# A change to a kernel

A Trainium2 kernel in raw Bass. Each change is traced through the code before it is run; then its result is given, and at the end why.

## The inputs

The reference program's inputs, by name, type and shape:

~~~text
L0_attn_x: float32 [16, 256, 256]
L0_attn_Wq_sem: float32 [256, 512]
L0_attn_Wk_sem: float32 [256, 128]
L0_attn_Wq_geo: float32 [256, 512]
L0_attn_Wk_geo: float32 [256, 128]
L0_attn_Wv: float32 [256, 256]
L0_attn_Wo: float32 [1024, 256]
L0_attn_logit_scale: float32 [16]
L0_ffn_w_router: float32 [256, 128]
L0_ffn_w_gate: float32 [256, 1024]
L0_ffn_w_up: float32 [256, 1024]
L0_ffn_w_down: float32 [128, 256]
L0_ffn_amplitudes: float32 [128, 8, 2]
L0_ffn_expert_scale: float32 [128]
L0_ffn_shared_w_gate: float32 [256, 256]
L0_ffn_shared_w_up: float32 [256, 256]
L0_ffn_shared_w_down: float32 [256, 256]
L0_c: float32 [16, 256]
L0_wmod: float32 [256, 1536]
~~~

## The kernel

This version passes the check below. Parts that the changes do not touch are left out, as marked.

~~~python
from contextlib import ExitStack
import concourse.bass as bass
from concourse import mybir
ALU = mybir.AluOpType
ACT = mybir.ActivationFunctionType
F32 = mybir.dt.float32
F32R = mybir.dt.float32r
BF16 = mybir.dt.bfloat16
X = mybir.AxisListType.X
P = 128
B, T, D = 16, 256, 256
NT = B * T // P
H, HKV, DH = 16, 4, 64
NP = 2
NK = P + NP
QC, KC, VC = H * DH, HKV * DH, HKV * DH
QKV = QC + KC + VC
NE, NB = 128, 8
NCH = 5
JH = H // HKV
Z_MAX, Z_ROW = 8, 14
LN_EPS, EPS = 1e-5, 1e-8
HIDE = -float(2 ** 30)
TAKEN = -3.0e38
C_ID = 0
C_COS1 = C_ID + P
C_SIN1 = C_COS1 + 32
C_COSL = C_SIN1 + 32
C_SINL = C_COSL + 32
C_ROT = C_SINL + 32
C_POOL0 = C_ROT + 64
C_POOL1 = C_POOL0 + 4
C_WS = C_POOL1 + 4
C_DI = C_WS + 64
C_DB = C_DI + 16
NTAB = C_DB + 8
A0, A1, A2, A3, AO, FM, FR = 0, 1, 2, 3, 4, 5, 6
def build(nc, x_in, wq_sem, wk_sem, wq_geo, wk_geo, wv, wo, logit_scale, w_router, w_gate, w_up,
          w_down, amplitudes, expert_scale, sw_gate, sw_up, sw_down, c_in, wmod, table, mask_in, out):
    gates_dram = nc.dram_tensor("gates", [B, 2, D], F32, kind="Internal").ap()
    rows_dram = nc.dram_tensor("rows", [3, B, D], F32, kind="Internal").ap()
    vw_dram = nc.dram_tensor("vw", [B, NP, H, D], F32, kind="Internal").ap()
    with ExitStack() as ctx:
        def sb(name, shape, dt=F32):
            return ctx.enter_context(nc.sbuf_tensor(name, shape, dt))
        def sem(name):
            return ctx.enter_context(nc.semaphore(name))
        ps = ctx.enter_context(nc.psum_tensor("ps", [P, 8, 512], F32))
        tab = sb("tab", [P, NTAB])
        ident = tab[:, C_ID:C_ID + P]
        rot_pool, pool1 = tab[:, C_ROT:C_ROT + 68], tab[:, C_POOL1:C_POOL1 + 4]
        x = sb("x", [P, NT, D])
        st = sb("st", [P, NT, 2])
        rs1 = sb("rs1", [P, NT])
        modT = sb("modT", [P, B, 8])
        wqkv_h = sb("wqkv_h", [P, 2, QKV], F32R)
        wqkv_l = sb("wqkv_l", [P, 2, QKV], F32R)
        wo_h = sb("wo_h", [P, 8, D], F32R)
        wo_l = sb("wo_l", [P, 8, D], F32R)
        wgu_h = sb("wgu_h", [P, 2, NCH, 512], F32R)
        wgu_l = sb("wgu_l", [P, 2, NCH, 512], F32R)
        wr_h = sb("wr_h", [P, 2, NE], F32R)
        wr_l = sb("wr_l", [P, 2, NE], F32R)
        wd_h = sb("wd_h", [P, 3, D], F32R)
        wd_l = sb("wd_l", [P, 3, D], F32R)
        mix = sb("mix", [P, NB])
        kpool = sb("kpool", [P, B, 2, NP])
        kpz_h = sb("kpz_h", [P, B, 2, 2, NP], F32R)
        kpz_l = sb("kpz_l", [P, B, 2, 2, NP], F32R)
        id16 = sb("id16", [P, P], BF16)
        mask16 = sb("mask16", [P, 2, NK], BF16)
        mhalf = sb("mhalf", [P, NT])
        probs = sb("probs", [P, H, NK])
        early = sb("early", [P, 1920])
        qk = early[:, 0:QC + KC].rearrange("p (h e) -> p h e", e=DH)
        rot1 = qk[:, :, 32:64]
        rot2 = early[:, 1280:1920].rearrange("p (h e) -> p h e", e=32)
        gate_a = sb("gate_a", [P, D])
        gate_f = sb("gate_f", [P, D])
        vwb = sb("vwb", [NP * H, D])
        mod_a = sb("mod_a", [P, 4])
        mod_f = sb("mod_f", [P, 4])
        xh = sb("xh", [P, D])
        hf = sb("hf", [P, 2, P])
        hh = sb("hh", [P, 2, P], F32R)
        hl = sb("hl", [P, 2, P], F32R)
        qT_h = sb("qT_h", [P, 8, P], F32R)
        qT_l = sb("qT_l", [P, 8, P], F32R)
        kT_h = sb("kT_h", [P, 2, 2, NK], F32R)
        kT_l = sb("kT_l", [P, 2, 2, NK], F32R)
        v_h = sb("v_h", [P, 2, 2, P], F32R)
        v_l = sb("v_l", [P, 2, 2, P], F32R)
        nmax = sb("nmax", [P, H])
        psums = sb("psums", [P, H])
        rinv = sb("rinv", [P, H])
        pT_h = sb("pT_h", [P, 2, 512], F32R)
        pT_l = sb("pT_l", [P, 2, 512], F32R)
        pp = sb("pp", [P, NP, H])
        ppT = sb("ppT", [NP * H, P])
        oT_h = sb("oT_h", [P, 8, P], F32R)
        oT_l = sb("oT_l", [P, 8, P], F32R)
        upd = sb("upd", [P, 2, D])
        first_upd = upd[:, 1, :]
        both = sb("both", [P, 2048])
        stage = [both[:, 1024 * i:1024 * i + 1024] for i in range(2)]
        th = [stage[0][:, 256 * i:256 * i + 256] for i in range(2)]
        act_g = [stage[0][:, 512 + 256 * i:768 + 256 * i] for i in range(2)]
        acc = stage[1][:, 0:256]
        mixed = [stage[1][:, 256 + 128 * i:384 + 128 * i] for i in range(2)]
        xh2 = stage[1][:, 512:768]
        hf2 = stage[1][:, 768:1024].rearrange("p (h n) -> p h n", h=2)
        prod = sb("prod", [P, 4, 256])
        shared2 = sb("shared", [P, 2, 256])
        shared = [shared2[:, u] for u in range(2)]
        bst = sb("bst", [P, 6])
        beat = sb("beat", [P, 2])
        leps = sb("leps", [P, 1])
        mv = sb("mv", [P, 2])
        veps = sb("veps", [P, 1])
        rs2 = sb("rs2", [P, 1])
        fh2, fl2 = sb("fh", [P, 2, 2, P], F32R), sb("fl", [P, 2, 2, P], F32R)
        fh, fl = [fh2[:, u] for u in range(2)], [fl2[:, u] for u in range(2)]
        lg = sb("lg", [P, NE])
        top8 = sb("top8", [P, 8])
        take = sb("take", [P, 8])
        nm = sb("nm", [P, 1])
        rest = sb("rest", [P, NE])
        ex = sb("ex", [P, NE])
        zsum = sb("zsum", [P, 1])
        s4 = sb("s4", [P, 1])
        den = sb("den", [P, 2])
        rn = sb("rn", [P, 1])
        coef = sb("coef", [P, NE])
        coefT = lg
        w8 = [sb(f"w8_{u}", [P, NB]) for u in range(2)]
        mT_h = sb("mT_h", [P, 3, P], F32R)
        mT_l = sb("mT_l", [P, 3, P], F32R)
        updf = sb("updf", [P, D])
        spare = probs[:].rearrange("p h k -> p (h k)")
        c_row = spare[0:B, 0:768].rearrange("p (a d) -> p a d", a=3)
        modrow = early[0:B, 0:6 * D]
# ... lines 142 to 147 left out
        amps = sb("amps", [P, 4])
        mask_f = upd[:].rearrange("p a d -> p (a d)")[:, 0:2 * NK]
        xh0 = [early[:, 512 * i:512 * i + 256] for i in range(2)]
        xh1 = [early[:, 512 * i + 256:512 * i + 512] for i in range(2)]
        mt = [early[:, 1024 + 136 * i:1160 + 136 * i].rearrange("p (h c) -> p h c", h=2) for i in range(2)]
        hpool = early[:, 1296:1424].rearrange("p (h r b) -> p h r b", h=2, r=4)
        hp_h, hp_l = [q[:, :, 64:64 + B].rearrange("p (h r) b -> p h r b", h=2) for q in (qT_h, qT_l)]
        ht = spare[:, 0:2048].rearrange("p (h c b i) -> p h c b i", h=2, c=4, b=B)
        ht_h = [oT_h[:].rearrange("p j n -> p (j n)"), oT_l[:].rearrange("p j n -> p (j n)")]
# ... lines 157 to 174 left out
        silu_a silu_row cT_ps cT_copied mod_ps modrow_done gate_fix modT_ps modT_done gates_st z_gate_ld
        lsc_exp lsc_done amp_d mix_done mask_done const_done q_scaled piece_hi piece_lo bn1 aggr1
        stats_done rs_var rs_done a_xh a_ps a_mt a_post ht_hi ht_lo a_kps a_diag a_spread a_kp_ps a_kp
        hp_hi hp_lo z_v_ps z_v_copied z_q_ps z_kp_ps z_chain z_exp z_row_ps z_rT z_rT_hi z_rT_lo z_vT_ps
        z_vT z_vT_hi z_vT_lo z_rows_ps z_rows z_rows_st z_vw_ps z_vw z_vw_st z_zero gate_a_ld gate_f_ld
        vw_ld row_ld xh_ready hT_ps hf_ready h_hi h_lo k_ps q_ps v_ps k_sem v_hi q_sem v_lo k_m q_m k_rot
        q_rot kT_ps qT_ps kpz kT_hi kT_lo qT_hi qT_lo s_ps nmax_ready exp_done rinv_ready p_ready pT_ps
        pT_hi pT_lo o_ps oT_hi_r oT_lo_r pp_ps ppT_ready y_ps upd_ready x_mid f_bn f_var f_veps f_rs f_xh
        f_hT_ps f_hf f_hi f_lo l_ps lg_ready top_ready nm_ready take_ready rest_ready ex_ready coef_ready
        den_ready rcp_ready cT2_ps cT2_ready w_ps w8_ready gu_ps th_ready ag_ready chunk_done mix_sum
        mixed_ready m_ps mT_hi_r mT_lo_r d_ps updf_ready x_done out_st""".split()
        S = {n: sem(n) for n in names}
        block = ctx.enter_context(nc.Block())
        def d_rows(ap):
            return ap.rearrange("(h p) n -> p h n", p=P)
        def halves(stg):
            return stg[:].rearrange("p (h n) -> p h n", h=2)
        wo_rows = wo.rearrange("(t s j e) n -> s t e j n", t=2, s=2, j=JH)
        PIECES = ["m0", "m1", "m2", "kv", "qs", "qg", "o0", "o1", "rd", "g0", "u0", "g1", "u1", "sh"]
        SPLIT = PIECES[3:]
        LOADS = {"kv": 3, "o0": 2, "o1": 2, "rd": 3, "sh": 2}
        def loads_to(i):
            return 16 * sum(LOADS.get(p, 1) for p in PIECES[i % 2:i + 1:2])
# ... lines 198 to 232 left out
        def beside(v):
            return v[:].rearrange("p t s (g e) -> p t (s g) e", e=DH)[:, :, 0:4:3, :]
        def real(n):
            return not isinstance(n, int) or 0 <= n < NT
        @block.sync
        def _(sp):
            sp.dma_start(c_row[:, 0, :], c_in).then_inc(S["c_ld"], 16)
            sp.dma_start(tab[:], table).then_inc(S["tab_ld"], 16)
            sp.dma_start(mask_f, mask_in).then_inc(S["mask_ld"], 16)
            sp.dma_start(lsc[:, 0, :], logit_scale.rearrange("(a h) -> a h", a=1).to_broadcast([P, H])
                         ).then_inc(S["small_ld"], 16)
# ... lines 244 to 277 left out
            def load_x(q):
                sp.dma_start(x[:, 8 * q:8 * q + 8, :], x_tiles[:, 8 * q:8 * q + 8, :]).then_inc(S[f"x_ld{q}"], 16)
# ... lines 280 to 299 left out
            def load_values(b):
                sp.dma_start(vwb[:], vw_dram[b].rearrange("k h n -> (k h) n")).then_inc(S["vw_ld"], 16)
            def load_updates(b):
                sp.dma_start(gate_a[:], gates_dram[b, 0:1, :].to_broadcast([P, D])).then_inc(S["gate_a_ld"], 16)
                for k, (lo, hi) in enumerate(((0, 63), (63, 127), (127, 128))):
                    sp.dma_start(first_upd[lo:hi], rows_dram[k, bass.ds(b, 1), :].to_broadcast([hi - lo, D])
                                 ).then_inc(S["row_ld"], 16)
            def load_gate_f(f):
                sp.dma_start(gate_f[:], gates_dram[f, 1:2, :].to_broadcast([P, D])).then_inc(S["gate_f_ld"], 16)
            def store(f):
                for u in range(2):
                    sp.wait_ge(S["x_done"], 2 * f + u + 2)
                    sp.dma_start(out[f, P * u:P * u + P, :], x[:, 2 * f + u, :]).then_inc(S["out_st"], 16)
# ... lines 313 to 333 left out
        def _(gp):
            gp.memset(leps[:], LN_EPS)
            gp.memset(mhalf[:], -0.5).then_inc(S["const_done"], 1)
            def inverse_std(q):
                c = slice(8 * q, 8 * q + 8)
                gp.wait_ge(S["stats_done"], 2 * q + 2)
                gp.tensor_scalar(rs1[:, c], st[:, c, 1], LN_EPS, None, ALU.add).then_inc(S["rs_var"], 1)
                gp.wait_ge(S["rs_var"], q + 1)
                gp.tensor_tensor(rs1[:, c], rs1[:, c], mhalf[:, c], ALU.pow).then_inc(S["rs_done"], 1)
# ... lines 343 to 362 left out
            def keys_and_queries(b):
                gp.wait_ge(S["k_m"], b + 1)
                gp.tensor_tensor(rot1[:, H:], rot1[:, H:], rot2[:, H:], ALU.add).then_inc(S["k_rot"], 1)
                gp.wait_ge(S["q_m"], b + 1)
                gp.tensor_tensor(rot1[:, 0:H], rot1[:, 0:H], rot2[:, 0:H], ALU.add).then_inc(S["q_rot"], 1)
            def normalise(b, t):
                gp.wait_ge(S["rinv_ready"], 2 * b + t + 1)
                scale = rinv[:, 8 * t:8 * t + 8].unsqueeze(2)
                gp.tensor_tensor(pp[:, :, 8 * t:8 * t + 8].rearrange("p k h -> p h k"),
                                 probs[:, 8 * t:8 * t + 8, P:NK], scale.to_broadcast([P, 8, NP]), ALU.mult)
                gp.tensor_tensor(probs[:, 8 * t:8 * t + 8, 0:P], probs[:, 8 * t:8 * t + 8, 0:P],
                                 scale.to_broadcast([P, 8, P]), ALU.mult).then_inc(S["p_ready"], 1)
            def ln2(n):
                gp.wait_ge(S["f_var"], n + 1)
                gp.tensor_tensor(veps[:], mv[:, 1:2], leps[:], ALU.add).then_inc(S["f_veps"], 1)
                gp.wait_ge(S["f_veps"], n + 1)
                gp.tensor_tensor(rs2[:], veps[:], mhalf[:, 0:1], ALU.pow).then_inc(S["f_rs"], 1)
            def mix_sum(n, u, k):
                gp.wait_ge(S["chunk_done"], NCH * n + k + 1 + 2)
                if k == 2:
                    if not (isinstance(n, int) and n == 0):
                        gp.wait_ge(S["mixed_ready"], n)
                    gp.tensor_tensor(acc, prod[:, 0, :], prod[:, 1, :], ALU.add).then_inc(S["mix_sum"], 1)
                else:
                    gp.wait_ge(S["mix_sum"], 3 * n + k - 2)
                    gp.tensor_tensor(acc, acc, prod[:, k - 1, :], ALU.add).then_inc(S["mix_sum"], 1)
                if k == 4:
                    gp.wait_ge(S["mix_sum"], 3 * n + 3)
# ... lines 391 to 423 left out
        def _(pe):
            def mm3(out_, lh, ll, rh, rl, start, stop, **kw):
                pe.matmul(out_, lh, rh, start=start, stop=False, **kw)
                pe.matmul(out_, lh, rl, start=False, stop=False, **kw)
                return pe.matmul(out_, ll, rh, start=False, stop=stop, **kw)
# ... lines 429 to 446 left out
            with pe.Fori(0, B // 2) as i:
                for p in range(2):
                    pe.wait_ge(S["a_xh"], 2 * i + p + 1)
                    for h in range(2):
                        o = ps[:, p, P * h:P * h + 68]
                        pe.matmul(o, xh0[p][:, P * h:P * h + P], rot_pool, start=True, stop=False,
                                  skip_group_check=True)
                        ins = pe.matmul(o[:, 64:68], xh1[p][:, P * h:P * h + P], pool1, start=False, stop=True,
                                        skip_group_check=True)
                    ins.then_inc(S["a_ps"], 1)
            pe.wait_ge(S["hp_lo"], 1)
            pe.wait_ge(S["piece_lo"], 3)
            for t in range(2):
                for h in range(2):
                    c = QC + P * t
                    mm3(ps[:, 4, 64 + 32 * t:96 + 32 * t], wqkv_h[:, h, c:c + P], wqkv_l[:, h, c:c + P],
                        hp_h[:, h, 0:2, :], hp_l[:, h, 0:2, :], h == 0, h == 1)
            for k, r in enumerate((3, 0, 1)):
                for h in range(2):
                    ins = mm3(ps[0:B, k // 2, 256 * (k % 2):256 * (k % 2) + 256], hp_h[:, h, r, :], hp_l[:, h, r, :],
                              wqkv_h[:, h, QC + KC:QKV], wqkv_l[:, h, QC + KC:QKV], h == 0, h == 1)
            ins.then_inc(S["z_v_ps"], 1)
            for t in range(2):
                for h in range(2):
                    ins = mm3(ps[0:B, 2 + t, :], hp_h[:, h, 2, :], hp_l[:, h, 2, :],
                              wqkv_h[:, h, 512 * t:512 * t + 512], wqkv_l[:, h, 512 * t:512 * t + 512],
                              h == 0, h == 1)
# ... lines 474 to 477 left out
            for a in range(2):
                for u in range(2):
                    for k in range(NP):
                        c = B * 16 * (NP * a + k) + P * u
                        for h in range(2):
                            ins = mm3(ps[:, 6 + a, P * (NP * u + k):P * (NP * u + k) + P], ht_h[h][:, c:c + P],
                                      ht_l[h][:, c:c + P], wk[0][:, h], wk[1][:, h], h == 0, h == 1)
            ins.then_inc(S["a_kps"], 1)
            def z_rows_T():
                pe.wait_ge(S["z_v_copied"], 1)
                for r in range(2):
                    for t in range(2):
                        ins = pe.transpose(ps[:, 6, 16 * (2 * r + t):16 * (2 * r + t) + 16],
                                           vrow[r][:, P * t:P * t + P], ident[0:B, 0:B])
                pe.wait_ge(S["z_chain"], Z_ROW)
                for j in range(8):
                    ins = pe.transpose(ps[:, 6, 64 + 16 * j:80 + 16 * j],
                                       tmpq[:, 2 * j:2 * j + 2, :], ident[0:B, 0:B])
                ins.then_inc(S["z_row_ps"], 1)
            def z_rows():
                pe.wait_ge(S["z_rT_lo"], 1)
                pe.wait_ge(S["z_vw"], 15)
                for j in range(8):
                    ins = mm3(ps[0:48, 7, 0:D], rT_h[:, j, :], rT_l[:, j, :], wo_h[:, j, :], wo_l[:, j, :],
                              j == 0, j == 7)
                ins.then_inc(S["z_rows_ps"], 1)
            def z_vw(p):
                j, s = p // 2, p % 2
                if p == 0:
                    pe.wait_ge(S["z_vT_lo"], 1)
                    pe.wait_ge(S["piece_lo"], 5)
                if p == 1:
                    pe.wait_ge(S["z_rT"], 1)
                if p >= 3:
                    pe.wait_ge(S["z_vw"], p - 2)
                r = slice(64 * s, 64 * s + 64)
                mm3(ps[0:NP * B, 5 + p % 3, 0:D], vT_h[r, j // 4, :], vT_l[r, j // 4, :], wo_h[r, j, :], wo_l[r, j, :],
                    True, True).then_inc(S["z_vw_ps"], 1)
            def to_features(b):
                pe.wait_ge(S["xh_ready"], b + 1)
                for h in range(2):
                    ins = pe.transpose(ps[:, A3, P * h:P * h + P], xh[:, P * h:P * h + P], ident)
                ins.then_inc(S["hT_ps"], 1)
            def project(b):
                pe.wait_ge(S["h_lo"], b + 1)
                if not (isinstance(b, int) and b == 0):
                    pe.wait_ge(S["exp_done"], 8 * b)
                for bank, lo, n in ((A2, QC, KC), (A0, 0, 512), (A1, 512, 512)):
                    for h in range(2):
                        ins = mm3(ps[:, bank, 0:n], hh[:, h, :], hl[:, h, :], wqkv_h[:, h, lo:lo + n],
                                  wqkv_l[:, h, lo:lo + n], h == 0, h == 1)
                    if bank == A2:
                        ins.then_inc(S["k_ps"], 1)
                ins.then_inc(S["q_ps"], 1)
            def project_v(b):
                if not (isinstance(b, int) and b == 0):
                    pe.wait_ge(S["pT_lo"], 4 * b)
                for h in range(2):
                    ins = mm3(ps[:, A3, 256:512], hh[:, h, :], hl[:, h, :], wqkv_h[:, h, QC + KC:QKV],
                              wqkv_l[:, h, QC + KC:QKV], h == 0, h == 1)
                ins.then_inc(S["v_ps"], 1)
            def keys_T(b):
                pe.wait_ge(S["k_rot"], b + 1)
                for t in range(2):
                    ins = pe.transpose(ps[:, A2, P * t:P * t + P], qk[:, H + 2 * t:H + 2 * t + 2, :], ident)
                ins.then_inc(S["kT_ps"], 1)
            def queries_T(b):
                pe.wait_ge(S["q_rot"], b + 1)
                for t in range(2):
                    for j in range(4):
                        p = 8 * t + 2 * j
                        ins = pe.transpose(ps[:, A0 + t, P * j:P * j + P], qk[:, p:p + 2, :], ident)
                    ins.then_inc(S["qT_ps"], 1)
            def scores(b, g):
                if g == 0:
                    pe.wait_ge(S["kT_lo"], b + 1)
                    pe.wait_ge(S["qT_lo"], 2 * b + 2)
                if g >= 3:
                    pe.wait_ge(S["exp_done"], 8 * b + g - 2)
                o = ps[:, A0 + g % 3, 0:2 * NK].rearrange("p (s k) -> p s k", k=NK)
                pe.matmul(o, id16[:], mask16[:], start=True, stop=False)
                mm3(o, qT_h[:, g, :], qT_l[:, g, :], kT_h[:, g // 4], kT_l[:, g // 4], False, True
                    ).then_inc(S["s_ps"], 1)
            def probs_T(b, t, s, more=True):
                n = 4 * b + 2 * t + s
                if s == 0:
                    pe.wait_ge(S["p_ready"], 2 * b + t + 1)
                if t == 0 and s == 0:
                    pe.wait_ge(S["v_lo"], b + 1)
                    if more:
                        pe.wait_ge(S["hf_ready"], b + 2)
                if t or s:
                    pe.wait_ge(S["pT_lo"], n)
                for j in range(4):
                    ins = pe.transpose(ps[:, A3, P * j:P * j + P], probs[:, 8 * t + 2 * j + s, 0:P], ident)
                ins.then_inc(S["pT_ps"], 1)
            def values(b, t):
                if t:
                    pe.wait_ge(S["oT_lo_r"], 2 * b + 1)
                for s in range(2):
                    pe.wait_ge(S["pT_lo"], 4 * b + 2 * t + s + 1)
                    ins = mm3(ps[:, AO, :], v_h[:, t, s, :], v_l[:, t, s, :], pT_h[:, s, :], pT_l[:, s, :],
                              s == 0, s == 1)
                ins.then_inc(S["o_ps"], 1)
            def pooled_T(b):
                pe.wait_ge(S["p_ready"], 2 * b + 2)
                pe.wait_ge(S["oT_lo_r"], 2 * b + 2)
                pe.transpose(ps[0:NP * H, AO, 256:384], pp[:].rearrange("p k h -> p (k h)"), ident
                             ).then_inc(S["pp_ps"], 1)
            def project_out(b):
                pe.wait_ge(S["oT_lo_r"], 2 * b + 2)
                pe.wait_ge(S["ppT_ready"], b + 1)
                pe.wait_ge(S["vw_ld"], 16 * b + 16)
                pe.matmul(ps[:, AO, 0:D], ppT[:], vwb[:], start=True, stop=False)
                for j in range(8):
                    ins = mm3(ps[:, AO, 0:D], oT_h[:, j, :], oT_l[:, j, :], wo_h[:, j, :], wo_l[:, j, :],
                              False, j == 7)
                ins.then_inc(S["y_ps"], 1)
            def f_features(n, u):
                pe.wait_ge(S["f_xh"], n + 1)
                if not (isinstance(n, int) and n == 0):
                    pe.wait_ge(S["w8_ready"], n)
                for h in range(2):
                    ins = pe.transpose(ps[:, FM, P * h:P * h + P], xh2[:, P * h:P * h + P], ident)
                ins.then_inc(S["f_hT_ps"], 1)
            def f_inner_T(n, u):
                pe.wait_ge(S["mixed_ready"], n + 1)
                if real(n + 2):
                    pe.wait_ge(S["f_hf"], n + 3)
                elif n == NT - 2:
                    pe.wait_ge(S["w8_ready"], NT)
                else:
                    pe.wait_ge(S["x_done"], NT)
                pe.transpose(ps[:, FM, 0:P], mixed[u], ident)
                for h in range(2):
                    ins = pe.transpose(ps[:, FM, P * (h + 1):P * (h + 2)], shared[u][:, P * h:P * h + P], ident)
                ins.then_inc(S["m_ps"], 1)
            def f_logits(n, u):
                pe.wait_ge(S["f_lo"], n + 1)
                if real(n - 2):
                    pe.wait_ge(S["mT_lo_r"], n - 1)
                for h in range(2):
                    ins = mm3(ps[:, FM, 256:384], fh[u][:, h, :], fl[u][:, h, :], wr_h[:, h, :], wr_l[:, h, :],
                              h == 0, h == 1)
                ins.then_inc(S["l_ps"], 1)
            def f_down(n):
                pe.wait_ge(S["mT_lo_r"], n + 1)
                if real(n + 2):
                    pe.wait_ge(S["top_ready"], n + 3)
                for k in range(3):
                    ins = mm3(ps[:, FM, 0:D], mT_h[:, k, :], mT_l[:, k, :], wd_h[:, k, :], wd_l[:, k, :],
                              k == 0, k == 2)
                ins.then_inc(S["d_ps"], 1)
            def f_coefT(n):
                pe.wait_ge(S["coef_ready"], n + 1)
                if real(n - 2):
                    pe.wait_ge(S["x_done"], n)
                pe.transpose(ps[:, FM, 384:512], coef[:], ident).then_inc(S["cT2_ps"], 1)
            def f_weights(n):
                pe.wait_ge(S["cT2_ready"], n + 1)
                pe.matmul(ps[:, FM, 0:NB], coefT[:], mix[:], start=True, stop=True).then_inc(S["w_ps"], 1)
            def f_chunk(n, u, k):
                bank = FR + (k + u) % 2
                pe.wait_ge(S["chunk_done"], NCH * n + k + 1)
                if k == 0:
                    pe.wait_ge(S["f_lo"], n + 1)
                for h in range(2):
                    ins = mm3(ps[:, bank, :], fh[u][:, h, :], fl[u][:, h, :], wgu_h[:, h, k, :],
                              wgu_l[:, h, k, :], h == 0, h == 1)
                ins.then_inc(S["gu_ps"], 1)
# ... lines 648 to 783 left out
            project_v(0)
            pe.wait_ge(S["mask_done"], 1)
            pe.wait_ge(S["z_zero"], 2)
            pe.wait_ge(S["mix_done"], 1)
# ... lines 788 to 793 left out
            body(B, False, False)
            body(B + 1, False, False)
        @block.scalar
        def _(act):
            act.wait_ge(S["small_ld"], 48)
            act.activation(lsc[:, 1, :], lsc[:, 0, :], ACT.Exp).then_inc(S["lsc_exp"], 1)
            act.wait_ge(S["c_ld"], 16)
            act.activation(c_row[:, 1, :], c_row[:, 0, :], ACT.Tanh, scale=0.5).then_inc(S["silu_t"], 1)
            for n in range(3):
                act.wait_ge(S["mod_ps"], n + 1)
                act.copy(modrow[:, 512 * n:512 * n + 512], ps[0:B, n, :]).then_inc(S["mod_ld"], 1)
            def split(i):
                name = SPLIT[i]
                if name in ("qs", "qg"):
                    act.wait_ge(S["q_scaled"], 1 + ("qs", "qg").index(name))
                else:
                    act.wait_ge(S[f"stage_ld{(i + 3) % 2}"], loads_to(i + 3))
                views = split_views(name, stage[(i + 3) % 2])
                for k, (src, hi, lo) in enumerate(views):
                    ins = act.copy(hi, src)
                    if k == len(views) - 1:
                        ins.then_inc(S["piece_hi"], 1)
# ... lines 816 to 820 left out
            def z_exp():
                act.wait_ge(S["z_chain"], Z_MAX)
                act.activation(sm127[:, 2:4, :], sm127[:, 0:2, :], ACT.Exp).then_inc(S["z_exp"], 1)
            def z_vw(p):
                act.wait_ge(S["z_vw_ps"], p + 1)
                if p == 8:
                    act.wait_ge(S["z_vw_st"], 32)
                act.copy(vws[:, p % 8, :], ps[0:NP * B, 5 + p % 3, 0:D]).then_inc(S["z_vw"], 1)
            def hidden(b):
                act.wait_ge(S["hT_ps"], b + 1)
                for h in range(2):
                    ins = act.activation(hf[:, h, :], ps[:, A3, P * h:P * h + P], ACT.Identity,
                                         bias=mod_a[:, 2 + h:3 + h], scale=mod_a[:, h:h + 1])
                ins.then_inc(S["hf_ready"], 1)
                act.wait_ge(S["hf_ready"], b + 1)
                act.copy(hh[:], hf[:]).then_inc(S["h_hi"], 1)
            def semantic_k(b):
                act.wait_ge(S["k_ps"], b + 1)
                act.copy(qk[:, H:, 0:32], ps[:, A2, 0:KC].rearrange("p (g e) -> p g e", e=DH)[:, :, 0:32]
                         ).then_inc(S["k_sem"], 1)
            def split_v(b):
                act.wait_ge(S["v_ps"], b + 1)
                act.copy(beside(v_h), ps[:, A3, 256:512].rearrange("p (t s e) -> p t s e", t=2, s=2)
                         ).then_inc(S["v_hi"], 1)
            def semantic_q(b):
                act.wait_ge(S["q_ps"], b + 1)
                act.copy(qk[:, 0:H, 0:32], ps[:, A0:A0 + 2, :].rearrange("p a (h e) -> p (a h) e", e=DH)[:, :, 0:32]
                         ).then_inc(S["q_sem"], 1)
            def split_k(b):
                act.wait_ge(S["kT_ps"], b + 1)
                for s in range(2):
                    r = slice(64 * s, 64 * s + 64)
                    ins = act.copy(kT_h[r, :, s, 0:P], ps[r, A2, 0:256].rearrange("p (t k) -> p t k", t=2))
                ins.then_inc(S["kT_hi"], 1)
            def split_q(b):
                for t in range(2):
                    act.wait_ge(S["qT_ps"], 2 * b + t + 1)
                    act.copy(qT_h[:, 4 * t:4 * t + 4, :], ps[:, A0 + t, :].rearrange("p (j k) -> p j k", j=4)
                             ).then_inc(S["qT_hi"], 1)
            def exps(b, g):
                act.wait_ge(S["nmax_ready"], 8 * b + g + 1)
                for s in range(2):
                    h = 2 * g + s
                    ins = act.activation(probs[:, h, :], ps[:, A0 + g % 3, NK * s:NK * s + NK], ACT.Exp,
                                         bias=nmax[:, h:h + 1], accum_out=psums[:, h:h + 1])
                ins.then_inc(S["exp_done"], 1)
            def split_probs(b, t, s):
                act.wait_ge(S["pT_ps"], 4 * b + 2 * t + s + 1)
                act.copy(pT_h[:, s, :], ps[:, A3, :]).then_inc(S["pT_hi"], 1)
            def split_out(b, t):
                act.wait_ge(S["o_ps"], 2 * b + t + 1)
                act.copy(oT_h[:, 4 * t:4 * t + 4, :], ps[:, AO, :].rearrange("p (j k) -> p j k", j=4)
                         ).then_inc(S["oT_hi_r"], 1)
            def pooled(b):
                act.wait_ge(S["pp_ps"], b + 1)
                act.copy(ppT[:], ps[0:NP * H, AO, 256:384]).then_inc(S["ppT_ready"], 1)
            def f_hidden(n, u):
                act.wait_ge(S["f_hT_ps"], n + 1)
                for h in range(2):
                    ins = act.activation(hf2[:, h, :], ps[:, FM, P * h:P * h + P], ACT.Identity,
                                         bias=mod_f[:, 2 + h:3 + h], scale=mod_f[:, h:h + 1])
                ins.then_inc(S["f_hf"], 1)
                act.wait_ge(S["f_hf"], n + 1)
                act.copy(fh[u][:], hf2).then_inc(S["f_hi"], 1)
            def f_route(n):
                act.wait_ge(S["nm_ready"], n + 1)
                act.activation(ex[:], lg[:], ACT.Exp, bias=nm[:, 0:1], accum_out=zsum[:]).then_inc(S["ex_ready"], 1)
            def f_coefT(n):
                act.wait_ge(S["cT2_ps"], n + 1)
                act.copy(coefT[:], ps[:, FM, 384:512]).then_inc(S["cT2_ready"], 1)
            def f_tanh(n, u, k):
                act.wait_ge(S["gu_ps"], NCH * n + k + 1)
                act.activation(th[(k + u) % 2], ps[:, FR + (k + u) % 2, 0:256], ACT.Tanh, scale=0.5
                               ).then_inc(S["th_ready"], 1)
            def f_inner(n):
                act.wait_ge(S["m_ps"], n + 1)
                act.copy(mT_h[:], ps[:, FM, 0:384].rearrange("p (k n) -> p k n", k=3)).then_inc(S["mT_hi_r"], 1)
# ... lines 898 to 1000 left out
            split_v(0)
            body(0, True, True)
            act.wait_ge(S["z_vw_st"], 64)
            body(1, True, True)
            with act.Fori(2, B - 1) as b:
                body(b, True, True)
            body(B - 1, True, False)
            body(B, False, False)
            body(B + 1, False, False)
        @block.vector
        def _(ve):
            cs1, sn1 = tab[:, C_COS1:C_COS1 + 32], tab[:, C_SIN1:C_SIN1 + 32]
            def carrier(s, value):
                ve.wait_ge(s, value)
                ve.tensor_copy(beat[:, 1:2], beat[:, 0:1])
            def over_heads(ap, n):
                return ap.unsqueeze(1).to_broadcast([ap.shape[0], n, ap.shape[1]])
            def rotate_products(m1, m2, src, cs, sn, n):
                ve.tensor_tensor(m1, src[:, :, 32:64], over_heads(cs, n), ALU.mult)
                ve.tensor_tensor(m2[:, :, 0:16], src[:, :, 48:64], over_heads(sn[:, 0:16], n), ALU.mult)
                return ve.tensor_tensor(m2[:, :, 16:32], src[:, :, 32:48], over_heads(sn[:, 16:32], n), ALU.mult)
            def statistics(q):
                ve.wait_ge(S[f"x_ld{q}"], 16)
                with ve.Fori(2 * q, 2 * q + 2) as i:
                    for u in range(4):
                        ins = ve.bn_stats(bst4[:, u, :], x[:, 4 * i + u, :])
                    ins.then_inc(S["bn1"], 1)
                    carrier(S["bn1"], i + 1)
                    for u in range(4):
                        ins = ve.bn_aggr(mv4[:, u, :], bst4[:, u, :])
                    ins.then_inc(S["aggr1"], 1)
                    ve.wait_ge(S["aggr1"], i + 1)
                    ve.tensor_scalar(st[:, bass.ds(4 * i, 4), :], mv4[:], 1.0, None, ALU.mult
                                     ).then_inc(S["stats_done"], 1)
            ve.wait_ge(S["silu_t"], 1)
            ve.scalar_tensor_tensor(c_row[:, 1, :], c_row[:, 1, :], 1.0, c_row[:, 0, :], ALU.add, ALU.mult
                                    ).then_inc(S["silu_a"], 1)
            ve.wait_ge(S["silu_a"], 1)
            ve.tensor_scalar(c_row[:, 2, :], c_row[:, 1, :], 0.5, None, ALU.mult).then_inc(S["silu_row"], 1)
            ve.wait_ge(S["cT_ps"], 1)
            ve.tensor_copy(cT[:], ps[:, AO, 0:32].rearrange("p (h b) -> p h b", h=2)).then_inc(S["cT_copied"], 1)
            ve.wait_ge(S["mask_ld"], 16)
            ve.tensor_copy(mask16[:], mask_f.rearrange("p (a k) -> p a k", a=2))
            ve.wait_ge(S["tab_ld"], 16)
            ve.tensor_copy(id16[:], ident).then_inc(S["mask_done"], 1)
            ve.memset(take[:], TAKEN)
            ve.memset(beat[:], 0.0)
            ve.memset(den[:], 0.0).then_inc(S["chunk_done"], 2)
            ve.memset(rn[:], 0.0).then_inc(S["x_done"], 1)
            ve.wait_ge(S["lsc_exp"], 1)
            ve.tensor_scalar(lsc[:, 0, :], lsc[:, 1, :], 32.0 ** -0.5, None, ALU.mult).then_inc(S["lsc_done"], 1)
            ve.wait_ge(S["small_ld"], 48)
            ve.tensor_tensor(amp[:], amp[:], amp[:], ALU.mult).then_inc(S["amp_d"], 1)
            ve.wait_ge(S["amp_d"], 1)
            ve.tensor_tensor(ampp[:], amp[:, :, 0], amp[:, :, 1], ALU.add).then_inc(S["amp_d"], 1)
            ve.wait_ge(S["amp_d"], 2)
            ve.tensor_reduce(amps[:, 0:1], ampp[:], X, ALU.add).then_inc(S["amp_d"], 1)
            ve.wait_ge(S["amp_d"], 3)
            ve.tensor_scalar(amps[:, 1:2], amps[:, 0:1], EPS, None, ALU.add).then_inc(S["amp_d"], 1)
            ve.wait_ge(S["amp_d"], 4)
            ve.reciprocal(amps[:, 3:4], amps[:, 1:2]).then_inc(S["amp_d"], 1)
            ve.wait_ge(S["amp_d"], 5)
            ve.tensor_scalar(mix[:], ampp[:], amps[:, 3:4], amps[:, 2:3], ALU.mult, ALU.mult
                             ).then_inc(S["mix_done"], 1)
            for q in range(2):
                statistics(q)
            ve.wait_ge(S["mod_ld"], 3)
            gates = modrow.rearrange("p (a k d) -> p a k d", a=2, k=3)[:, :, 2, :]
            ups = modrow.rearrange("p (a k d) -> p a k d", a=2, k=3)[:, :, 1, :]
            g_sign, g_neg = upd[0:B], prod[0:B, 0:2, :]
            ve.tensor_scalar(ups, ups, 1.0, None, ALU.add).then_inc(S["modrow_done"], 4)
            ve.wait_ge(S["mask_done"], 1)
            ve.tensor_scalar(g_sign, gates, 0.0, 2.0, ALU.is_ge, ALU.mult).then_inc(S["gate_fix"], 1)
            ve.wait_ge(S["gate_fix"], 1)
            ve.tensor_scalar(g_neg, gates, -1.0, None, ALU.mult).then_inc(S["gate_fix"], 1)
            ve.wait_ge(S["gate_fix"], 2)
            ve.tensor_tensor(gates, gates, g_neg, ALU.max).then_inc(S["gate_fix"], 1)
            ve.wait_ge(S["gate_fix"], 3)
            ve.tensor_scalar(gates, gates, 0.25, None, ALU.max).then_inc(S["gate_fix"], 1)
            ve.wait_ge(S["gate_fix"], 4)
            ve.scalar_tensor_tensor(gates, g_sign, -1.0, gates, ALU.add, ALU.mult).then_inc(S["gate_fix"], 1)
            ve.wait_ge(S["modT_ps"], 1)
            ve.tensor_copy(modT[:], ps[:, AO, 32:160].rearrange("p (k b) -> p b k", k=8)).then_inc(S["modT_done"], 1)
# ... lines 1084 to 1087 left out
            ve.wait_ge(S["z_zero"], 1)
            for k in (kT_h, kT_l):
                for s in range(2):
                    r = slice(64 - 64 * s, 128 - 64 * s)
# ... lines 1092 to 1100 left out
            def first_norm(b, p):
                for u, dst in ((0, xh0[p]), (1, xh1[p])):
                    ins = ve.tensor_scalar(dst, x[:, 2 * b + u, :], st[:, 2 * b + u, 0:1],
                                           rs1[:, bass.ds(2 * b + u, 1)], ALU.subtract, ALU.mult)
                ins.then_inc(S["a_xh"], 1)
            def first_scaled(b, p):
                ve.wait_ge(S["a_ps"], b + 1)
                if not (isinstance(b, int) and b < 2):
                    ve.wait_ge(S["a_post"], b - 1)
                ve.tensor_tensor(mt[p], ps[:, p, 0:2 * P].rearrange("p (h c) -> p h c", h=2)[:, :, 0:68],
                                 modT[:, b, 0:2].unsqueeze(2).to_broadcast([P, 2, 68]), ALU.mult
                                 ).then_inc(S["a_mt"], 1)
            def first_shifted(b, p):
                ve.wait_ge(S["a_mt"], b + 1)
                for h in range(2):
                    shift = modT[:, b, 2 + h:3 + h]
                    ve.tensor_scalar(hpool[:, h, :, b], mt[p][:, h, 64:68], shift, None, ALU.add)
                    ins = ve.scalar_tensor_tensor(ht[:, h, :, b, :],
                                                  tab[:, C_WS:C_WS + 64].rearrange("p (c i) -> p c i", i=16), shift,
                                                  mt[p][:, h, 0:64].rearrange("p (c i) -> p c i", i=16),
                                                  ALU.mult, ALU.add)
                ins.then_inc(S["a_post"], 1)
# ... lines 1123 to 1143 left out
            def link(ins):
                z[0] += 1
                ins.then_inc(S["z_chain"], 1)
                ve.wait_ge(S["z_chain"], z[0])
            def z_scores(k):
                for t in range(2):
                    kk = kprow[:, k, P * t:P * t + P].unsqueeze(1).to_broadcast([B, 4, P])
                    q4 = q127[:, 8 * t:8 * t + 8, :].rearrange("p (j s) e -> p j (s e)", j=4)
                    d4 = dots[:, 8 * t:8 * t + 8, :].rearrange("p (j s) e -> p j (s e)", j=4)
                    ins = ve.tensor_tensor(d4, q4, kk, ALU.mult)
                link(ins)
                link(ve.tensor_reduce(s127[:, k, :], dots, X, ALU.add))
            def z_max():
                link(ve.tensor_tensor(sm127[:, 4, :], s127[:, 0, :], s127[:, 1, :], ALU.max))
                for k in range(NP):
                    ins = ve.tensor_tensor(sm127[:, k, :], s127[:, k, :], sm127[:, 4, :], ALU.subtract)
                link(ins)
                assert z[0] == Z_MAX
            def z_probs():
                ve.wait_ge(S["z_exp"], 1)
                link(ve.tensor_tensor(sm127[:, 4, :], sm127[:, 2, :], sm127[:, 3, :], ALU.add))
                link(ve.reciprocal(sm127[:, 5, :], sm127[:, 4, :]))
                for k in range(NP):
                    ins = ve.tensor_tensor(s127[:, k, :], sm127[:, 2 + k, :], sm127[:, 5, :], ALU.mult)
                link(ins)
            def z_weigh(k):
                for t in range(2):
                    dst = (dots, tmpq)[k][:, 8 * t:8 * t + 8, :].rearrange("p (j s) e -> p j s e", j=4)
                    vv = vrow[1 + k][:, P * t:P * t + P].rearrange("p (s e) -> p s e", s=2).unsqueeze(1)
                    pp = s127[:, k, 8 * t:8 * t + 8].rearrange("p (j s) -> p j s", j=4).unsqueeze(3)
                    ins = ve.tensor_tensor(dst, vv.to_broadcast([B, 4, 2, DH]), pp.to_broadcast([B, 4, 2, DH]),
                                           ALU.mult)
                link(ins)
            def z_row():
                link(ve.tensor_tensor(tmpq, tmpq, dots, ALU.add))
                assert z[0] == Z_ROW
            def z_split():
# ... lines 1181 to 1193 left out
            def z_rows():
                ve.wait_ge(S["z_rows_ps"], 1)
                ve.wait_ge(S["z_gate_ld"], 48)
                ve.tensor_tensor(rows_sb, ps[0:48, 7, 0:D], gate_a[0:48], ALU.mult).then_inc(S["z_rows"], 1)
            def normed(b):
                ve.tensor_scalar(mod_a[:], modT[:, b, 0:4], 1.0, None, ALU.mult)
                ve.tensor_scalar(xh[:], x[:, 2 * b + 1, :], st[:, 2 * b + 1, 0:1], rs1[:, bass.ds(2 * b + 1, 1)],
                                 ALU.subtract, ALU.mult).then_inc(S["xh_ready"], 1)
            def split_h(b):
                ve.wait_ge(S["h_hi"], b + 1)
                ve.tensor_tensor(hl[:], hf[:], hh[:].bitcast(F32), ALU.subtract).then_inc(S["h_lo"], 1)
            def rotate_k(b):
                ve.wait_ge(S["k_sem"], b + 1)
                rotate_products(rot1[:, H:], rot2[:, H:], ps[:, A2, 0:KC].rearrange("p (g e) -> p g e", e=DH),
                                cs1, sn1, HKV).then_inc(S["k_m"], 1)
            def split_v(b):
                ve.wait_ge(S["v_hi"], b + 1)
                ve.tensor_tensor(beside(v_l), ps[:, A3, 256:512].rearrange("p (t s e) -> p t s e", t=2, s=2),
                                 beside(v_h).bitcast(F32), ALU.subtract).then_inc(S["v_lo"], 1)
            def rotate_q(b):
                ve.wait_ge(S["q_sem"], b + 1)
                rotate_products(rot1[:, 0:H], rot2[:, 0:H],
                                ps[:, A0:A0 + 2, :].rearrange("p a (h e) -> p (a h) e", e=DH),
                                cs1, sn1, H).then_inc(S["q_m"], 1)
            def split_k(b):
                ve.wait_ge(S["kT_hi"], b + 1)
                for s in range(2):
                    r = slice(64 * s, 64 * s + 64)
                    ins = ve.tensor_tensor(kT_l[r, :, s, 0:P], ps[r, A2, 0:256].rearrange("p (t k) -> p t k", t=2),
                                           kT_h[r, :, s, 0:P].bitcast(F32), ALU.subtract)
                ve.tensor_scalar(kT_h[:, :, :, P:NK], kpz_h[:, b], 1.0, None, ALU.mult)
                ve.tensor_scalar(kT_l[:, :, :, P:NK], kpz_l[:, b], 1.0, None, ALU.mult).then_inc(S["kT_lo"], 1)
            def split_q(b):
                for t in range(2):
                    ve.wait_ge(S["qT_hi"], 2 * b + t + 1)
                    ve.tensor_tensor(qT_l[:, 4 * t:4 * t + 4, :], ps[:, A0 + t, :].rearrange("p (j k) -> p j k", j=4),
                                     qT_h[:, 4 * t:4 * t + 4, :].bitcast(F32), ALU.subtract
                                     ).then_inc(S["qT_lo"], 1)
            def maxima(b, g):
                ve.wait_ge(S["s_ps"], 8 * b + g + 1)
                ve.tensor_reduce(nmax[:, 2 * g:2 * g + 2],
                                 ps[:, A0 + g % 3, 0:2 * NK].rearrange("p (s k) -> p s k", k=NK), X, ALU.max,
                                 negate=True).then_inc(S["nmax_ready"], 1)
            def inverse_sums(b, t):
                ve.wait_ge(S["exp_done"], 8 * b + 4 * t + 4)
                ve.reciprocal(rinv[:, 8 * t:8 * t + 8], psums[:, 8 * t:8 * t + 8]).then_inc(S["rinv_ready"], 1)
            def split_probs(b, t, s):
                ve.wait_ge(S["pT_hi"], 4 * b + 2 * t + s + 1)
                ve.tensor_tensor(pT_l[:, s, :], ps[:, A3, :], pT_h[:, s, :].bitcast(F32), ALU.subtract
                                 ).then_inc(S["pT_lo"], 1)
            def split_out(b, t):
                ve.wait_ge(S["oT_hi_r"], 2 * b + t + 1)
                ve.tensor_tensor(oT_l[:, 4 * t:4 * t + 4, :], ps[:, AO, :].rearrange("p (j k) -> p j k", j=4),
                                 oT_h[:, 4 * t:4 * t + 4, :].bitcast(F32), ALU.subtract
                                 ).then_inc(S["oT_lo_r"], 1)
            def add_first(b):
                ve.wait_ge(S["row_ld"], 48 * b + 48)
                ve.tensor_tensor(x[:, 2 * b, :], x[:, 2 * b, :], first_upd, ALU.add)
            def add_attention(b):
                ve.wait_ge(S["gate_a_ld"], 16 * b + 16)
                ve.wait_ge(S["y_ps"], b + 1)
                ve.tensor_tensor(upd[:, 0, :], ps[:, AO, 0:D], gate_a[:], ALU.mult).then_inc(S["upd_ready"], 1)
                ve.wait_ge(S["upd_ready"], b + 1)
                ve.tensor_tensor(x[:, 2 * b + 1, :], x[:, 2 * b + 1, :], upd[:, 0, :], ALU.add
                                 ).then_inc(S["x_mid"], 1)
            def f_norm(n, f, u):
                if u == 0:
                    ve.wait_ge(S["x_mid"], f + 1)
                    ve.tensor_scalar(mod_f[:], modT[:, f, 4:8], 1.0, None, ALU.mult)
                ve.bn_stats(bst[:], x[:, n, :]).then_inc(S["f_bn"], 1)
                carrier(S["f_bn"], n + 1)
                ve.bn_aggr(mv[:], bst[:]).then_inc(S["f_var"], 1)
                ve.wait_ge(S["f_rs"], n + 1)
                ve.wait_ge(S["f_var"], n + 1)
                ve.tensor_scalar(xh2, x[:, n, :], mv[:, 0:1], rs2[:, 0:1], ALU.subtract, ALU.mult
                                 ).then_inc(S["f_xh"], 1)
            def f_split(n, u):
                ve.wait_ge(S["f_hi"], n + 1)
                ve.tensor_tensor(fl[u][:], hf2, fh[u][:].bitcast(F32), ALU.subtract).then_inc(S["f_lo"], 1)
            def f_top4(n):
                ve.wait_ge(S["l_ps"], n + 1)
                ve.tensor_copy(lg[:], ps[:, FM, 256:384]).then_inc(S["lg_ready"], 1)
                ve.max(top8[:], ps[:, FM, 256:384]).then_inc(S["top_ready"], 1)
                ve.wait_ge(S["top_ready"], n + 1)
                ve.tensor_copy(take[:, 0:4], top8[:, 0:4]).then_inc(S["take_ready"], 1)
                ve.wait_ge(S["take_ready"], n + 1)
                ve.tensor_scalar(nm[:], top8[:, 0:1], -1.0, None, ALU.mult).then_inc(S["nm_ready"], 1)
                ve.match_replace(rest[:], take[:], lg[:], TAKEN).then_inc(S["rest_ready"], 1)
            def f_coefficients(n):
                ve.wait_ge(S["rest_ready"], n + 1)
                ve.wait_ge(S["ex_ready"], n + 1)
                ve.scalar_tensor_tensor(coef[:], rest[:], 0.999 * TAKEN, ex[:], ALU.is_le, ALU.mult,
                                        accum_out=s4[:]).then_inc(S["coef_ready"], 1)
                ve.wait_ge(S["coef_ready"], n + 1)
                ve.scalar_tensor_tensor(den[:, 0:1], zsum[:], EPS, s4[:], ALU.mult, ALU.add
                                        ).then_inc(S["den_ready"], 1)
                ve.wait_ge(S["den_ready"], n + 1)
                ve.reciprocal(den[:, 1:2], den[:, 0:1]).then_inc(S["rcp_ready"], 1)
                ve.wait_ge(S["rcp_ready"], n + 1)
            def f_weights(n, u):
                ve.wait_ge(S["w_ps"], n + 1)
                ve.tensor_scalar(w8[u][:], ps[:, FM, 0:NB], den[:, 1:2], 0.5, ALU.mult, ALU.mult
                                 ).then_inc(S["w8_ready"], 1)
            def f_chunk(n, u, k):
                r = (k + u) % 2
                ve.wait_ge(S["th_ready"], NCH * n + k + 1)
                bank = ps[:, FR + r, :]
                ve.scalar_tensor_tensor(act_g[r], th[r], 1.0, bank[:, 0:256], ALU.add, ALU.mult
                                        ).then_inc(S["ag_ready"], 1)
                ve.wait_ge(S["ag_ready"], NCH * n + k + 1)
# ... lines 1304 to 1309 left out
                if not (isinstance(n, int) and n == 0):
                    ve.wait_ge(S["mix_sum"], 3 * n - 3 + max(1, k - 1))
                for i in range(2):
                    ins = ve.scalar_tensor_tensor(prod[:, k - 1, P * i:P * i + P], act_g[r][:, P * i:P * i + P],
# ... lines 1314 to 1316 left out
            def f_inner(n):
                ve.wait_ge(S["mT_hi_r"], n + 1)
                ve.tensor_tensor(mT_l[:], ps[:, FM, 0:384].rearrange("p (k n) -> p k n", k=3),
                                 mT_h[:].bitcast(F32), ALU.subtract).then_inc(S["mT_lo_r"], 1)
            def f_add(n, f, u):
                ve.wait_ge(S["d_ps"], n + 1)
                if u == 0:
                    ve.wait_ge(S["gate_f_ld"], 16 * f + 16)
                ve.tensor_tensor(updf[:], ps[:, FM, 0:D], gate_f[:], ALU.mult).then_inc(S["updf_ready"], 1)
                ve.wait_ge(S["updf_ready"], n + 1)
                ve.tensor_tensor(x[:, n, :], x[:, n, :], updf[:], ALU.add).then_inc(S["x_done"], 1)
            def body(b, back, front):
                m0, m1, m2 = 2 * b - 3, 2 * b - 2, 2 * b - 1
# ... lines 1330 to 1504 left out
_INS = ['L0_attn_x', 'L0_attn_Wq_sem', 'L0_attn_Wk_sem', 'L0_attn_Wq_geo', 'L0_attn_Wk_geo', 'L0_attn_Wv',
# ... lines 1506 to 1513 left out
    def rotary(pos, c, s):
        ang = (pos.astype(np.float32)[:, None] * freq).astype(np.float32)
        tab[:, c:c + 32] = np.concatenate([np.cos(ang), np.cos(ang)], 1)
        tab[:, s:s + 32] = np.concatenate([-np.sin(ang), np.sin(ang)], 1)
# ... lines 1518 to 1536 left out
def kernel(**inputs):
# ... lines 1538 to 1544 left out
    for name, a in named:
        arrays[f"in_{name}_dram"] = a
        args.append(nc.dram_tensor(f"in_{name}_dram", a.shape, mybir.dt.from_np(a.dtype), kind="ExternalInput").ap())
    args.append(nc.dram_tensor("out_0_dram", (B, T, D), F32, kind="ExternalOutput").ap())
# ... lines 1549 to 1552 left out
~~~

## The check

Each version is built for the chip and then run in the instruction-level simulator with its race detector on. The run must end, and the outputs must be finite and agree with the reference within bounds. A version can fail by a data race, a semaphore race, a deadlock, NaN or inf, wrong values, a read of memory that it has not written, or a refusal by the build. The simulator fills memory that was never written with NaN and refuses most reads of bytes that still belong to an earlier tile.

## Change 1, to the kernel above

~~~diff
--- before.py
+++ after.py
@@ -22,6 +22,7 @@
 LN_EPS, EPS = 1e-5, 1e-8
 HIDE = -float(2 ** 30)
 TAKEN = -3.0e38
+BIG = 3.0e38
 C_ID = 0
 C_COS1 = C_ID + P
 C_SIN1 = C_COS1 + 32
@@ -67,8 +68,7 @@
         kpool = sb("kpool", [P, B, 2, NP])
         kpz_h = sb("kpz_h", [P, B, 2, 2, NP], F32R)
         kpz_l = sb("kpz_l", [P, B, 2, 2, NP], F32R)
-        id16 = sb("id16", [P, P], BF16)
-        mask16 = sb("mask16", [P, 2, NK], BF16)
+        hide = sb("hide", [P, NK])
         mhalf = sb("mhalf", [P, NT])
         probs = sb("probs", [P, H, NK])
         early = sb("early", [P, 1920])
@@ -113,7 +113,7 @@
         shared2 = sb("shared", [P, 2, 256])
         shared = [shared2[:, u] for u in range(2)]
         bst = sb("bst", [P, 6])
-        beat = sb("beat", [P, 2])
+        beat = sb("beat", [P, 10])
         leps = sb("leps", [P, 1])
         mv = sb("mv", [P, 2])
         veps = sb("veps", [P, 1])
@@ -521,7 +521,7 @@
             def project(b):
                 pe.wait_ge(S["h_lo"], b + 1)
                 if not (isinstance(b, int) and b == 0):
-                    pe.wait_ge(S["exp_done"], 8 * b)
+                    pe.wait_ge(S["nmax_ready"], 8 * b)
                 for bank, lo, n in ((A2, QC, KC), (A0, 0, 512), (A1, 512, 512)):
                     for h in range(2):
                         ins = mm3(ps[:, bank, 0:n], hh[:, h, :], hl[:, h, :], wqkv_h[:, h, lo:lo + n],
@@ -553,10 +553,9 @@
                     pe.wait_ge(S["kT_lo"], b + 1)
                     pe.wait_ge(S["qT_lo"], 2 * b + 2)
                 if g >= 3:
-                    pe.wait_ge(S["exp_done"], 8 * b + g - 2)
+                    pe.wait_ge(S["nmax_ready"], 8 * b + g - 2)
                 o = ps[:, A0 + g % 3, 0:2 * NK].rearrange("p (s k) -> p s k", k=NK)
-                pe.matmul(o, id16[:], mask16[:], start=True, stop=False)
-                mm3(o, qT_h[:, g, :], qT_l[:, g, :], kT_h[:, g // 4], kT_l[:, g // 4], False, True
+                mm3(o, qT_h[:, g, :], qT_l[:, g, :], kT_h[:, g // 4], kT_l[:, g // 4], True, True
                     ).then_inc(S["s_ps"], 1)
             def probs_T(b, t, s, more=True):
                 n = 4 * b + 2 * t + s
@@ -861,8 +860,8 @@
                 act.wait_ge(S["nmax_ready"], 8 * b + g + 1)
                 for s in range(2):
                     h = 2 * g + s
-                    ins = act.activation(probs[:, h, :], ps[:, A0 + g % 3, NK * s:NK * s + NK], ACT.Exp,
-                                         bias=nmax[:, h:h + 1], accum_out=psums[:, h:h + 1])
+                    ins = act.activation(probs[:, h, :], probs[:, h, :], ACT.Exp, bias=nmax[:, h:h + 1],
+                                         scale=-1.0, accum_out=psums[:, h:h + 1])
                 ins.then_inc(S["exp_done"], 1)
             def split_probs(b, t, s):
                 act.wait_ge(S["pT_ps"], 4 * b + 2 * t + s + 1)
@@ -1040,9 +1039,8 @@
             ve.wait_ge(S["cT_ps"], 1)
             ve.tensor_copy(cT[:], ps[:, AO, 0:32].rearrange("p (h b) -> p h b", h=2)).then_inc(S["cT_copied"], 1)
             ve.wait_ge(S["mask_ld"], 16)
-            ve.tensor_copy(mask16[:], mask_f.rearrange("p (a k) -> p a k", a=2))
+            ve.tensor_copy(hide[:], mask_f[:, 0:NK]).then_inc(S["mask_done"], 1)
             ve.wait_ge(S["tab_ld"], 16)
-            ve.tensor_copy(id16[:], ident).then_inc(S["mask_done"], 1)
             ve.memset(take[:], TAKEN)
             ve.memset(beat[:], 0.0)
             ve.memset(den[:], 0.0).then_inc(S["chunk_done"], 2)
@@ -1231,9 +1229,12 @@
                                      ).then_inc(S["qT_lo"], 1)
             def maxima(b, g):
                 ve.wait_ge(S["s_ps"], 8 * b + g + 1)
-                ve.tensor_reduce(nmax[:, 2 * g:2 * g + 2],
-                                 ps[:, A0 + g % 3, 0:2 * NK].rearrange("p (s k) -> p s k", k=NK), X, ALU.max,
-                                 negate=True).then_inc(S["nmax_ready"], 1)
+                ve.tensor_copy(beat[:, 2 + g:3 + g], beat[:, 0:1])
+                for s in range(2):
+                    h = 2 * g + s
+                    ins = ve.tensor_tensor_reduce(probs[:, h, :], ps[:, A0 + g % 3, NK * s:NK * s + NK], hide[:],
+                                                  -1.0, BIG, ALU.add, ALU.min, accum_out=nmax[:, h:h + 1])
+                ins.then_inc(S["nmax_ready"], 1)
             def inverse_sums(b, t):
                 ve.wait_ge(S["exp_done"], 8 * b + 4 * t + 4)
                 ve.reciprocal(rinv[:, 8 * t:8 * t + 8], psums[:, 8 * t:8 * t + 8]).then_inc(S["rinv_ready"], 1)
~~~

### Trace

1. The hunks, in order.
- Constant BIG = 3.0e38 is added.
- `id16` and `mask16` go; `hide` [P, NK] F32 comes.
- `beat` grows from 2 to 10 columns.
- `project` waits on nmax_ready at 8b in place of exp_done.
- `scores` waits on nmax_ready at 8b+g-2. The mask matmul goes and mm3 takes start=True, in banks A0..A2.
- `exps` reads `probs` instead of PSUM, in place, with scale -1.0.
- In the vector preamble `hide` is copied from mask_f[:, 0:NK] and carries mask_done.
- `maxima` becomes a copy into `beat[:, 2 + g:3 + g]` plus two tensor_tensor_reduce writing `probs` and `nmax`.

2. Space. `id16` held 256 bytes and `mask16` 2·130·2 = 520. `hide` takes 520 and `beat` 32 more, so the total shrinks. Column 2+g runs 2..9 inside width 10.

3. Who writes `hide` before its first read? `ve.tensor_copy(hide[:], mask_f[:, 0:NK]).then_inc(S["mask_done"], 1)`, after mask_ld 16. VectorE itself later runs `ve.wait_ge(S["mask_done"], 1)` before g_sign overwrites `upd`, which mask_f aliases. That one line settles both the read of `hide` in `maxima` and the overwrite of the mask source. mask_done still reaches exactly 1, which is what PE waits for. The `tab_ld` wait stays on VectorE. The printed PE code no longer uses `id16`.

4. Is half of the mask enough? The old `mask16` [P,2,NK] was added unchanged to every g, with axis s the head parity (h = 2g+s). Giving both heads half 0 is right if both halves are equal. The lines building mask_in are left out; the printed use shows a mask over query and key only, with no other per-head meaning.

5. Arithmetic. The operands are scores, hide, -1.0, BIG, add, min. Taken as (s + hide)·(-1), then min from 3.0e38, this gives probs = -(s+hide) and nmax = -max(s+hide). The exp then computes exp(-1·probs + nmax) = exp(s+hide-max), since by the Trainium skill's ScalarE page ACTIVATE computes func(scale·in + bias). A hidden key gives about 2^30 in `probs`, below BIG, and exp returns 0. The full row of 130 columns is covered, so the pooled columns 128 and 129 are included. The order in which the instruction applies its scale is not stated by the Trainium skill; the operand order fits this reading, and the sign used in `exps` agrees with it.

6. Legality. VectorE reads one tensor from PSUM and one from SBUF. The Trainium skill's PSUM page allows at most one PSUM tensor input, so this is within the rule. Outputs are SBUF fp32 [P,130], accumulator [P,1]. All operands start at partition 0.

7. Does start=True cover what is read? In mm3 only the first matmul has start=True, and all three write the same 2·130 = 260 columns. The first clears and overwrites, the others add. `maxima` reads NK·s to NK·s+130 for s = 0, 1, exactly those 260.

8. PSUM reuse. For b=0, g=3 goes to bank A0 and waits nmax_ready ≥ 1, which is maxima(0,0), the reader of A0. For g=7, bank A1, the wait is 6: maxima g=5 would be the sixth, and scores g=4 was its predecessor, long covered. For b=5, g=4, bank A1, the wait is 42, which is g=1 done. With ScalarE no longer reading these banks in `exps`, is any reader left out? The bank's only remaining reader there is VectorE, whose last instruction carries the increment. project(b) for b ≥ 1 waits 8b: all eight maxima of b-1. The two reduces sit on one strict FIFO queue, and the increment is on the second; the semaphore does not name the first separately, but VectorE's skill page says that the next operation does not start until the pipe has emptied.

9. Within `maxima`, do neighbours depend on each other? The copy reads beat[:, 0:1], zeroed in the preamble, and writes a column nobody reads. The two reduces write different rows of `probs` and different columns of `nmax`. There is no read after write between them, so the skill's warning that DRAIN does not protect such a read finds no pair here. The reader, ScalarE, waits nmax_ready 8b+g+1.

10. The moved write: VectorE now writes `probs` at maxima(b,g), earlier than ScalarE did. Can it hit PE transposes or GpSimd scaling of b-1? `normalise` ends in p_ready, and probs_T(b-1,t,0) waits p_ready 2(b-1)+t+1. maxima(b,g) waits `s_ps` 8b+g+1 from PE. If scores(b) follows probs_T(b-1) on PE, those reads have completed, since matmuls complete in program order by the TensorE page. The body is partly left out. project_v(b) waits pT_lo 4b, so all four probs_T(b-1) precede it, and the printed `project_v(0)` stands ahead of body(0); this places scores(b) after project_v(b). The pooled read of `probs[..., P:NK]` precedes p_ready on GpSimd: each core serves its own partitions in order.

11. `nmax` and `psums`. maxima(b,g) overwrites `nmax` that exps(b-1,g) read. exp_done 8(b-1)+8 is waited by inverse_sums(b-1,1) on VectorE, and p_ready feeds PE before the next scores, so the read is over. exps(b) writes `psums` after nmax_ready, which VectorE gives after its earlier reciprocal.

12. First trip, b=0: `probs` shares bytes with `spare` (c_row, ht and others). VectorE's own uses precede in its queue, and its waits on `z_chain` ahead of maxima(0,0) cover them. PE's transposes of c_row precede scores(0) in its queue. ScalarE's z_exp is waited by z_probs. Some views, such as rows_sb and vws, are defined in left-out lines. ScalarE waits z_vw_st 64 only after body(0), in which the old exps(0) already wrote all of `probs`, so vws would not lie there. The location of rows_sb is not visible.

13. Deadlock? nmax_ready at the same counts is reached before exp_done was, because exps waits for it. Each replaced wait is therefore weaker, and no new cycle forms. Final nmax_ready is 8·16 = 128, with increments still one per g.

14. Weighing. No printed line gives a fault. The riskiest access is the VectorE write of `probs` at maxima(b,g) against PE's reads of b-1; `ve.wait_ge(S["s_ps"], 8 * b + g + 1)` closes it given PE order. Remaining doubts are the unseen `spare` views and the scale convention of the new instruction. The forecast is that the version passes.

Verdict before the run: it passes the check (chance of passing: 80 in 100).

### Result

The version passed the check. It also gave the right result on a Trainium2 chip.

## Why change 1 passed

A near version failed with a data race:

~~~text
RaceCondition: Single-core race (core 0)
WRITE(beat) without proper synchronization with prior op WRITE(beat) which is DVE instruction #297, but this WRITE is only synchronized with DVE instructions through #296.
Prior Instruction I-3150 : DVE TensorCopy wait:S[s_ps]>=2 out=[dt.float32@beat_set+1:[[2, 128], [1, 1]]] in=[dt.float32@beat_set:[[2, 128], [1, 1]]] 
Current Instruction I-3154 : DVE TensorCopy wait:S[s_ps]>=3 out=[dt.float32@beat_set+1:[[2, 128], [1, 1]]] in=[dt.float32@beat_set:[[2, 128], [1, 1]]] 
~~~

From that version to this one:

~~~diff
--- before.py
+++ after.py
@@ -114,5 +114,5 @@
         shared = [shared2[:, u] for u in range(2)]
         bst = sb("bst", [P, 6])
-        beat = sb("beat", [P, 2])
+        beat = sb("beat", [P, 10])
         leps = sb("leps", [P, 1])
         mv = sb("mv", [P, 2])
@@ -1229,5 +1229,6 @@
                                      ).then_inc(S["qT_lo"], 1)
             def maxima(b, g):
-                carrier(S["s_ps"], 8 * b + g + 1)
+                ve.wait_ge(S["s_ps"], 8 * b + g + 1)
+                ve.tensor_copy(beat[:, 2 + g:3 + g], beat[:, 0:1])
                 for s in range(2):
                     h = 2 * g + s
~~~

The place easiest to break is the small copy in front of the two reduces in `maxima`. In the near version `carrier(S["s_ps"], 8 * b + g + 1)` made it write `beat[:, 1:2]` for every g. The message pairs the copy waiting `S[s_ps]>=2` (I-3150) with the one waiting `S[s_ps]>=3` (I-3154). The second is synchronized with DVE only through #296, while the earlier write is #297.

The code shows why: `scores` waits on `nmax_ready` only for g >= 3, so s_ps 3 says nothing about the copy made at s_ps 2. The rule that two writes of the same bytes on one DVE queue need synchronization comes from the message.

Here `ve.tensor_copy(beat[:, 2 + g:3 + g], beat[:, 0:1])` gives each of the eight values of g its own column, 2 to 9, inside `[P, 10]`. A column is rewritten only one b later. By then `project` has waited `pe.wait_ge(S["nmax_ready"], 8 * b)`, fed by reduces queued behind every copy of the previous b, and `maxima` waits on PE's later `s_ps`.

The original kernel had no copy in `maxima`. The chip also gave the right result; the near version's chip behaviour is not run.

The trace in hindsight. The forecast was right, but the trace never tested the deciding write-after-write. Step 9 looked at the copy only for readers ("writes a column nobody reads"), so the reuse of a `beat` column by the next b stayed open; step 8's wait on 8b is what closes it.

Step 8 is false in "g=7, bank A1, the wait is 6": it is 0+7-2 = 5, which is maxima g=4, the previous user of A1. Its use of the pipe emptying also omits the page's statement that an op which is not held starts earlier.

Steps 10 and 12 rested partly on left-out body and view lines, and steps 4 and 5 on the unseen mask and scale convention. The passing result supports all four.

To carry over. When a dummy DVE write is added to a repeated step, check its destination against its own previous write: either a semaphore path or an explicit drain must order the two, or each must have its own column until such an order exists.
